# A change to a kernel

A Trainium2 kernel in raw Bass. Each change is traced through the code before it is run; then its result is given, and at the end why.

## The kernel

This version passes the check below. Parts that the changes do not touch are left out, as marked.

~~~python
from contextlib import ExitStack
import concourse.bass as bass
# ... lines 3 to 8 stand in the diff
P = 128
D = 64
K = 3
A = 3
TN = 125
LN_EPS = 1e-5
SIGMA_EPS = 1e-14
def gnn_kernel(nc, x, src, dst, attr, g, mu, sigma, root_w, bias, w_self1, w_neigh1, b1,
               w_self2, w_neigh2, b2, out):
    N = x.shape[0]
    E = src.shape[0]
    NT = N // TN
    NB = E // P
    CH = 125
    BC = NB // CH
    SB = 5
    NS = BC // SB
# ... lines 26 to 33 stand in the diff
            return ctx.enter_context(nc.sbuf_tensor(name, shape, dt))
        def ps(name, shape):
# ... lines 36 to 57 stand in the diff
        pidx = sb("pidx", [P, 1])
        ident = sb("ident", [P, P])
        later = sb("later", [P, P])
        tile_base = sb("tile_base", [P, NT])
        span = sb("span", [P, 2])
        spi = sb("spi", [P, 2], I32)
        sq_t = sb("sq_t", [P, 2])
# ... lines 65 to 72 stand in the diff
        w2 = sb("w2", [P, D])
        rcount = sb("rcount", [P, NT])
# ... lines 75 to 80 stand in the diff
        s_src = sem("s_src")
        s_attr = sem("s_attr")
        s_const = sem("s_const")
# ... lines 84 to 90 stand in the diff
        s_wt = sem("s_wt")
        s_wp = sem("s_wp")
# ... lines 93 to 126 stand in the diff
            last = 2 * D if n == 0 else 0
            def group(c, s, i):
                if n:
                    own = 0 if n == 1 else 2 * D
                    act.wait_ge(passes[n]["done"], 1)
                    act.wait_ge(e["tr"], c + 1)
                    act.copy(cat[0:TN, s, :, 0:D],
                             acc[0:TN, bass.ds(c * GT, GT), own:own + D]).then_inc(e["cata"], 1)
                act.wait_ge(e["tr"], c + 3)
# ... lines 136 to 142 left out
            if n == 0:
                act.wait_ge(e["finv"], 1)
                act.activation(f[:, :, 2 * D:3 * D], f[:, :, 0:D], ACT.Silu).then_inc(e["fina"], 1)
            if n != 1:
                act.wait_ge(e["finv"], 2)
                act.activation(f[:, :, D:2 * D], f[:, :, 0:D], ACT.Square).then_inc(e["fina"], 1)
                act.wait_ge(e["finv"], 3)
                act.activation(stat[0:TN, 2, :], stat[0:TN, 1, :], ACT.Sqrt, bias=eps_t[0:TN, :],
                               scale=1.0 / D).then_inc(e["fina"], 1)
        def epilogue_dve(dve, n, link):
            e, m = epis[n], passes[n]
# ... lines 154 to 160 stand in the diff
                dve.wait_ge(e["tr"], c + 1)
                if n == 0:
                    nc.vector.tensor_tensor(cat[0:TN, s, :, 0:K * D], acc[0:TN, bass.ds(c * GT, GT), 0:K * D],
                                            rc[:, :, None].broadcast_to([TN, GT, K * D]), ALU.mult).then_inc(e["catv"], 1)
                    dve.wait_ge(e["tr"], c + 3)
                    nc.vector.tensor_copy(catT[:, s, 1], ptr[s][1][:, 0:GT * TN].rearrange("p (t q) -> p t q", t=GT)).then_inc(e["evv"], 1)
                else:
                    nc.vector.tensor_tensor(cat[0:TN, s, :, D:2 * D], acc[0:TN, bass.ds(c * GT, GT), D:2 * D],
                                            rc[:, :, None].broadcast_to([TN, GT, D]), ALU.mult).then_inc(e["catv"], 1)
# ... lines 170 to 179 left out
                nc.vector.tensor_scalar(c, c, 0.0, None, ALU.max).then_inc(e["fin"], 1)
# ... lines 181 to 184 left out
                nc.vector.tensor_tensor(a, a, b, ALU.add).then_inc(e["finv"], 1)
                dve.wait_ge(e["fina"], 1)
                link(nc.vector.tensor_tensor(a, b, c, ALU.add))
            else:
                link(nc.vector.tensor_tensor(a, a, b, ALU.add))
                dve.sem_inc(e["finv"], 1)
            link(nc.vector.tensor_reduce(stat[0:TN, 0, :], a, AX_X, ALU.add))
            link(nc.vector.tensor_scalar(stat[0:TN, 0, :], stat[0:TN, 0, :], 1.0 / D, None, ALU.mult))
            nc.vector.tensor_tensor(a, a, stat[0:TN, 0, :, None].broadcast_to([TN, NT, D]), ALU.subtract).then_inc(e["finv"], 1)
            dve.wait_ge(e["fina"], 2 if n == 0 else 1)
            dve.wait_ge(e["finv"], 2)
            nc.vector.tensor_reduce(stat[0:TN, 1, :], b, AX_X, ALU.add).then_inc(e["finv"], 1)
# ... lines 197 to 202 stand in the diff
            sp.dma_start(dst_nat.bitcast(I32), nat(dst)).then_inc(s_load, 16)
            sp.dma_start(attr_nat.rearrange("p e a -> p (e a)"),
                         attr.rearrange("(q e) a -> q (e a)", q=CH)).then_inc(s_attr, 16)
            sp.dma_start(src_nat.bitcast(I32), nat(src)).then_inc(s_src, 16)
            for h in range(2):
                sp.dma_start(w0[h * D:(h + 1) * D, 0, :], g[:, h * D:(h + 1) * D]).then_inc(s_wt, 16)
            sp.dma_start(w0[0:D, 1, :], g[:, 2 * D:3 * D]).then_inc(s_wt, 16)
            sp.dma_start(w0[D:P, 1, :], root_w).then_inc(s_wt, 16)
# ... lines 211 to 216 stand in the diff
                sp.wait_ge(e["tr"], c + 1)
                sp.wait_ge(e["keep"], c + 1)
                sp.dma_start(cat[0:TN, s, :, 3 * D:4 * D],
                             xg[:, bass.ds(c * GT, GT), :]).then_inc(e[f"x{s}"], 16)
# ... lines 221 to 228 stand in the diff
        @block.gpsimd
        def _(pool):
            nc.gpsimd.iota(iota[:], pattern=[[1, P]], base=0, channel_multiplier=0,
                           allow_small_or_imprecise_dtypes=True).then_inc(s_const, 1)
            nc.gpsimd.iota(pidx[:], pattern=[[1, 1]], base=0, channel_multiplier=1,
# ... lines 234 to 254 stand in the diff
            act.dma_start(musig[:, 1, :], sigma.rearrange("k a -> (k a)").partition_broadcast(P)).then_inc(s_pre, 16)
            for j, b in enumerate((bias, b1, b2)):
                act.dma_start(bias_t[:, j, :], b.partition_broadcast(P)).then_inc(s_wt, 16)
            act.wait_ge(s_attr, 16)
            act.wait_ge(s_v, 1)
            for j in range(K * A):
                if j:
                    act.wait_ge(s_sq, 2 * j)
                act.activation(sq_nat, attr_nat[:, :, j % A], ACT.Square,
# ... lines 264 to 318 stand in the diff
                def group(c, s, i):
                    if n:
                        pe.wait_ge(e["cata"], c + 1)
                    else:
                        pe.wait_ge(e[f"x{s}"], 16 * (i + 1))
                    pe.wait_ge(e["catv"], c + 1)
                    for h in range(len(weights)):
                        for t in range(GT):
                            mm = pe.transpose(ptr[s][h][:, t * TN:(t + 1) * TN],
# ... lines 328 to 333 left out
                    for t in range(GT):
                        for h in range(len(weights)):
                            mm = pe.matmul(pout[s][0:TN, t * D:(t + 1) * D], catT[:, s, h, t, :], weights[h],
# ... lines 337 to 340 left out
        def _(dve):
            chain = [0]
            def link(ins):
                chain[0] += 1
                ins.then_inc(s_v, 1)
                dve.wait_ge(s_v, chain[0])
# ... lines 347 to 351 left out
            dve.wait_ge(s_const, 3)
            nc.vector.tensor_scalar(consts[:, 2, :], consts[:, 1, :], SIGMA_EPS, -2.0, ALU.add, ALU.mult)
            nc.vector.memset(eps_t[:], LN_EPS)
            link(nc.vector.tensor_scalar(ident[:], iota[:], pidx[:, 0:1], None, ALU.is_equal))
            nc.vector.reciprocal(consts[:, 3, :], consts[:, 2, :])
            link(nc.vector.tensor_scalar(later[:], iota[:], pidx[:, 0:1], None, ALU.is_gt))
            dve.wait_ge(s_load, 16)
# ... lines 359 to 364 stand in the diff
                if a == 0:
                    nc.vector.tensor_scalar(w_nat[:, k, :], sq_nat, consts[0:CH, 3, j:j + 1], None,
                                            ALU.mult).then_inc(s_sq, 1)
# ... lines 368 to 373 stand in the diff
            link(nc.vector.tensor_scalar(sq_t[0:CH], span[0:CH], 1.0 / TN, None, ALU.mult))
            link(nc.vector.tensor_copy(spi[0:CH], sq_t[0:CH]))
            link(nc.vector.tensor_copy(sq_t[0:CH], spi[0:CH]))
            for _ in range(1):
                link(nc.vector.scalar_tensor_tensor(fix[0:CH], sq_t[0:CH], float(TN), span[0:CH], ALU.mult, ALU.is_gt))
# ... lines 379 to 382 left out
            link(nc.vector.tensor_copy(win[0:CH, 0:1], sq_t[0:CH, 0:1]))
            link(nc.vector.tensor_tensor(win[0:CH, 1:2], sq_t[0:CH, 1:2], sq_t[0:CH, 0:1], ALU.subtract))
            nc.vector.tensor_scalar(win[0:CH, 1:2], win[0:CH, 1:2], 1.0, None, ALU.add).then_inc(s_wp, 1)
            for n, (f, k, m) in enumerate(evs):
# ... lines 387 to 424 stand in the diff
                        for t in range(NS):
                            nc.vector.tensor_tensor(
                                onehot[:, t, :, 0:TN],
# ... lines 428 to 445 stand in the diff
def kernel(**inputs):
    import numpy as np
    import concourse.bacc as bacc
    from concourse.bass_utils import run_bass_kernel_spmd
    nc = bacc.Bacc("TRN2", target_bir_lowering=False, num_devices=1)
    arrays, args = {}, []
    for name in _INS:
        a = np.ascontiguousarray(inputs[name])
        arrays[f"in_{name}"] = a
        args.append(nc.dram_tensor(f"in_{name}", a.shape, mybir.dt.from_np(a.dtype), kind="ExternalInput").ap())
    shape = arrays["in_x"].shape
    args.append(nc.dram_tensor("out", shape, F32, kind="ExternalOutput").ap())
# ... lines 458 to 460 left out
~~~

## The check

Each version is built for the chip and then run in the instruction-level simulator with its race detector on. The run must end, and the outputs must be finite and agree with the reference within bounds. A version can fail by a data race, a semaphore race, a deadlock, NaN or inf, wrong values, a read of memory that it has not written, or a refusal by the build. The simulator fills memory that was never written with NaN and refuses most reads of bytes that still belong to an earlier tile.

## Change 1, to the kernel above

~~~diff
--- before.py
+++ after.py
@@ -3,6 +3,9 @@
 from concourse import mybir
 F32 = mybir.dt.float32
 I32 = mybir.dt.int32
+I16 = mybir.dt.int16
+F16 = mybir.dt.float16
+BF16 = mybir.dt.bfloat16
 ALU = mybir.AluOpType
 ACT = mybir.ActivationFunctionType
 AX_X = mybir.AxisListType.X
@@ -26,8 +29,29 @@
     GT = 4
     NG = NT // GT
     assert NT * TN == N and NB * P == E and CH * BC == NB and NS * SB == BC and NG * GT == NT
+    PC = 50
+    PB = PC * BC
+    PAD = 3
+    GN = 5
+    TG = TN // GN
+    PAIRS = CH // 2
+    GP = 21
+    NGT = TN * GP
+    SQ = N // TN
+    CW = SQ * GN
+    KEY = 512
+    EXACT = 2048
+    SAFE = EXACT // (2 * P)
+    HALF = SQ // 2
+    MOST = 60
+    STORED = MOST + -(-2 * PAIRS // TG)
+    LP = (CH - PC) // 2
+    assert CW <= KEY and NGT >= PAIRS * (TG * NT // PAIRS + 2) and (LP + 1) * 2 > CH - PC
     AW = K * D + 1
     table1 = nc.dram_tensor("table_x1", [N, D], F32).ap()
+    w_dram = nc.dram_tensor("edge_weights", [P, K, NB], F32).ap()
+    group_dram = nc.dram_tensor("group_table", [2, NGT], I32).ap()
+    counts = nc.dram_tensor("counts", [STORED, TN, SQ, P], F16).ap()
     table2 = nc.dram_tensor("table_h", [N, D], F32).ap()
     with ExitStack() as ctx:
         def sb(name, shape, dt=F32):
@@ -36,22 +60,50 @@
             return ctx.enter_context(nc.psum_tensor(name, shape, F32))
         def sem(name):
             return ctx.enter_context(nc.semaphore(name))
-        src_col = sb("src_col", [P, NB], I32)
-        dst_col = sb("dst_col", [P, NB])
-        w_col = sb("w_col", [P, K, NB])
+        src_col = sb("src_col", [P, NB], I16)
+        dst_col = sb("dst_col", [P, NB], I16)
+        w_now = sb("w_now", [P, 2, K, BC])
+        key_col = sb("key_col", [P, PB + PAD])
+        sp_col = sb("sp_col", [P, PB + PAD])
         acc = sb("acc", [P, NT, AW])
         gath = sb("gath", [P, 2, BC, D])
-        wgath = sb("wgath", [P, BC, AW])
+        wide = sb("wide", [P, SQ * K * D // 2])
+        wgath = wide[:, 0:BC * AW].rearrange("p (b a) -> p b a", b=BC)
+        w_col = wide[:, 0:K * NB].rearrange("p (k b) -> p k b", k=K)
+        split = wide[:].bitcast(BF16).rearrange("p (s k d) -> p s k d", s=SQ, k=K)
+        tile_a = sb("tile_a", [P, SQ, P], F16)
+        cell_oh = sb("cell_oh", [P, 2, KEY], F16)
+        sp_oh = sb("sp_oh", [P, 2, P], F16)
+        iota_h = sb("iota_h", [P, KEY], F16)
+        zero_h = sb("zero_h", [P, P], F16)
+        key_base = sb("key_base", [P, 1])
+        group_first = sb("group_first", [P, GP + 1])
+        below = sb("below", [P, GP + 1])
+        gtab = sb("gtab", [P, 3, GP])
+        gtab_i = sb("gtab_i", [P, 2, GP], I32)
+        cell_max = sb("cell_max", [P, 2])
+        bad_col = sb("bad_col", [P, 1])
+        row = sb("row", [1, 3, P])
+        num = sb("num", [1, 8])
+        num_i = sb("num_i", [1, 8], I32)
+        dense_sum = sb("dense_sum", [P, D])
         onehot = sb("onehot", [P, NS, SB, P])
         idx = sb("idx", [P, 2, BC], I32)
         local = sb("local", [P, BC])
         acc_flat = acc[:].rearrange("p t a -> p (t a)")
         attr_nat = acc_flat[0:CH, 0:A * BC * P].rearrange("p (e a) -> p e a", a=A)
         w_nat = acc_flat[0:CH, A * BC * P:2 * A * BC * P].rearrange("p (k e) -> p k e", k=K)
-        dst_nat = wgath[:].rearrange("p b a -> p (b a)")[0:CH, 0:BC * P]
-        src_nat = gath[:].rearrange("p s b d -> p (s b d)")[0:CH, 0:BC * P]
+        ab = tile_a[:].rearrange("p s d -> p (s d)").bitcast(F32)
+        dst_nat = ab[0:CH, 0:BC * P]
+        src_nat = ab[0:CH, BC * P:2 * BC * P]
         sq_nat = onehot[:].rearrange("p n b c -> p (n b c)")[0:CH, 0:BC * P]
-        assert 2 * A * BC * P <= NT * AW and BC * P <= BC * AW
+        t_nat = [wide[0:CH, j * BC * P:(j + 1) * BC * P] for j in range(3)]
+        gflat = gath[:].rearrange("p s b d -> p (s b d)")
+        first_dst = gflat[0:TN, 0:PB]
+        unused = gflat[0:TN, BC * P // 2:BC * P // 2 + PB]
+        group_tab = acc[TN:TN + 1].rearrange("o t a -> o (t a)")[:, 0:2 * NGT].bitcast(I32) \
+            .rearrange("o (j g) -> o j g", j=2)
+        assert 2 * A * BC * P <= NT * AW and PB <= BC * P // 2
         musig = sb("musig", [P, 2, K * A])
         consts = sb("consts", [P, 4, K * A])
         iota = sb("iota", [P, P])
@@ -65,8 +117,9 @@
         fix = sb("fix", [P, 2])
         win = sb("win", [P, 2])
         win_tab = sb("win_tab", [1, 3, P], I32)
-        cat = sb("cat", [P, 2, GT, 2 * P])
-        catT = sb("catT", [P, 2, 2, GT, TN])
+        cat = wide[:, 0:2 * GT * 2 * P].rearrange("p (s t c) -> p s t c", s=2, t=GT)
+        catT = onehot[:].rearrange("p n b c -> p (n b c)")[:, 0:4 * GT * TN] \
+            .rearrange("p (s h t q) -> p s h t q", s=2, h=2, t=GT)
         bias_t = sb("bias_t", [P, 3, D])
         w0 = sb("w0", [P, 2, D])
         w1 = sb("w1", [P, D])
@@ -75,6 +128,7 @@
         stat = sb("stat", [P, 4, NT])
         eps_t = sb("eps_t", [P, 1])
         sums = ps("sums", [P, 512])
+        cells = ps("cells", [P, 512])
         ptr = [[ps(f"ptr{s}{h}", [P, 512]) for h in range(2)] for s in range(2)]
         pout = [ps(f"pout{s}", [P, 512]) for s in range(2)]
         s_load = sem("s_load")
@@ -84,7 +138,21 @@
         s_pre = sem("s_pre")
         s_sq = sem("s_sq")
         s_wexp = sem("s_wexp")
-        s_nat = [sem(f"s_nat{f}") for f in range(5)]
+        s_nat = [sem(f"s_nat{f}") for f in range(7)]
+        s_wdram = sem("s_wdram")
+        s_first = sem("s_first")
+        s_gdram = sem("s_gdram")
+        s_gtab = sem("s_gtab")
+        s_base = sem("s_base")
+        s_cready = sem("s_cready")
+        s_cused = sem("s_cused")
+        s_cells = sem("s_cells")
+        s_evac = sem("s_evac")
+        s_aout = sem("s_aout")
+        s_cmax = sem("s_cmax")
+        s_start = sem("s_start")
+        s_flag = sem("s_flag")
+        s_high = sem("s_high")
         s_tr = sem("s_tr")
         s_evv = sem("s_evv")
         s_eva = sem("s_eva")
@@ -93,34 +161,47 @@
         s_tab = sem("s_tab")
         s_v = sem("s_v")
         s_table = sem("s_table")
-        passes = []
-        for p in range(3):
-            passes.append({k: sem(f"s{p}_{k}") for k in (
-                "idx", "gath0", "gath1", "gfree", "wg", "local", "oh", "ohused", "added", "done")})
-        epis = []
-        for p in range(3):
-            epis.append({k: sem(f"e{p}_{k}") for k in (
-                "x0", "x1", "cata", "catv", "tr", "eva", "evv", "mm", "z", "keep", "fin", "finv", "fina", "seq")})
+        common = ("idx", "gath0", "gath1", "gfree", "local", "oh", "ohused", "added")
+        sage = ("done", "a0", "a1", "afree0", "afree1", "dense", "split", "splitv")
+        passes = [{k: sem(f"s{p}_{k}") for k in common + more} for p, more in enumerate((
+            ("wg", "w0", "w1", "done"), sage, sage, (), ()))]
+        common = ("catv", "tr", "eva", "mm", "z", "fin")
+        epis = [{k: sem(f"e{p}_{k}") for k in common + more} for p, more in enumerate((
+            ("x0", "x1", "evv", "keep", "finv", "fina"), ("cata",), ("cata", "finv", "fina")))]
         s_out = sem("s_out")
         s_tick = sem("s_tick")
+        s_tickv = sem("s_tickv")
         block = ctx.enter_context(nc.Block())
-        FIELDS = 5
+        FIELDS = 7
         EV = [(k, min(4, BC - k)) for k in range(0, BC, 4)]
         evs = [(f, k, m) for f in range(FIELDS) for k, m in EV]
-        nats = [src_nat, dst_nat] + [w_nat[:, k, :] for k in range(K)]
-        cols = [src_col[:], dst_col[:]] + [w_col[:, k, :] for k in range(K)]
+        nats = [src_nat, dst_nat, t_nat[2][0:PC], t_nat[0][0:PC]] + [w_nat[:, k, :] for k in range(K)]
+        cols = [src_col[:], dst_col[:], key_col[:, 0:PB], sp_col[:, 0:PB]] + [w_col[:, k, :] for k in range(K)]
+        firsts = [pout[0], pout[1], cells]
         banks = [ptr[0][0], ptr[0][1], ptr[1][0], ptr[1][1]]
-        def pairs(eng, n, body):
+        def pairs(eng, n, body, after=None):
             with eng.Fori(0, n // 2, 1) as i:
                 body(i * 2, 0, i)
                 body(i * 2 + 1, 1, i)
+                if after:
+                    after()
             if n % 2:
                 body(n - 1, 0, n // 2)
+        def counter(eng, name):
+            r = eng.alloc_register(name)
+            eng.reg_mov(r, 0)
+            return r
+        def within(v, lo, hi, why):
+            return nc.s_assert_within(v, lo, hi, skip_runtime_bounds_check_because=why)
+        def number(eng, j, lo, hi):
+            return eng.value_load(num_i[0:1, j:j + 1], min_val=lo, max_val=hi)
+        T_N, Q2, Q3, BAD = range(4)
         tables = [x, table1, table2]
         def evacuate(eng, n, f, k, m, done):
             eng.wait_ge(s_tr, n + 1)
             o = cols[f].rearrange("p (q k) -> p k q", k=BC)[:, k:k + m, :]
-            i = banks[n % 4][:, 0:m * CH].rearrange("p (k q) -> p k q", k=m)
+            nq = nats[f].shape[0]
+            i = banks[n % 4][:, 0:m * nq].rearrange("p (k q) -> p k q", k=m)
             (eng.copy if eng is nc.scalar else eng.tensor_copy)(o, i).then_inc(done, 1)
         def epilogue_act(act, n):
             e = epis[n]
@@ -154,7 +235,7 @@
             if n == 0:
                 link(nc.vector.tensor_scalar(rcount[0:TN, :], acc[0:TN, :, K * D], 1.0, None, ALU.max))
                 link(nc.vector.reciprocal(rcount[0:TN, :], rcount[0:TN, :]))
-            for free in ("tr", "z", "keep"):
+            for free in ("tr", "z", "keep")[:3 if n == 0 else 2]:
                 dve.sem_inc(e[free], 2)
             def group(c, s, i):
                 rc = rcount[0:TN, bass.ds(c * GT, GT)]
@@ -197,6 +278,36 @@
             dve.wait_ge(e["fina"], 3 if n == 0 else 2)
             link(nc.vector.reciprocal(stat[0:TN, 3, :], stat[0:TN, 2, :]))
             nc.vector.tensor_tensor(a, a, stat[0:TN, 3, :, None].broadcast_to([TN, NT, D]), ALU.mult).then_inc(e["fin"], 1)
+        def load_counts(sp, m):
+            sp.wait_ge(s_flag, 2)
+            with sp.If(number(sp, BAD, 0, 1) < 1):
+                sp.wait_ge(m["split"], 1)
+                n = number(sp, T_N, 1, MOST)
+                with sp.Fori(0, n, 1) as t:
+                    for h in range(2):
+                        sp.wait_ge(m[f"afree{h}"], t + 1)
+                        sp.dma_start(tile_a[0:TN, h * HALF:(h + 1) * HALF, :],
+                                     counts[bass.ds(t, 1), :, h * HALF:(h + 1) * HALF, :]
+                                     .rearrange("o p s d -> (o p) s d")).then_inc(m[f"a{h}"], 16)
+        def split_act(act, n):
+            m = passes[n + 1]
+            feat = (acc[0:TN, :, 0:D], acc[0:TN, :, 2 * D:3 * D])[n]
+            rest = acc[0:TN, :, D:2 * D]
+            act.wait_ge(epis[n]["fin"], 1)
+            act.sem_inc(m["split"], 1)
+            for k in range(K):
+                if k:
+                    act.wait_ge(m["splitv"], k)
+                act.copy(split[0:TN, :, k, :], feat if k == 0 else rest).then_inc(m["split"], 1)
+        def split_dve(n, link):
+            m, e = passes[n], nc.vector
+            feat = (acc[0:TN, :, 0:D], acc[0:TN, :, 2 * D:3 * D])[n - 1]
+            rest = acc[0:TN, :, D:2 * D]
+            for k in range(K - 1):
+                e.wait_ge(m["split"], k + 2)
+                e.tensor_tensor(rest, feat if k == 0 else rest, split[0:TN, :, k, :], ALU.subtract).then_inc(m["splitv"], 1)
+                e.wait_ge(m["splitv"], k + 1)
+            e.wait_ge(m["split"], K + 1)
         @block.sync
         def _(sp):
             nat = lambda a: a.rearrange("(q e) -> q e", q=CH)
@@ -211,6 +322,19 @@
             for t, a, b in ((w1, w_self1, w_neigh1), (w2, w_self2, w_neigh2)):
                 sp.dma_start(t[0:D, :], a).then_inc(s_wt, 16)
                 sp.dma_start(t[D:P, :], b).then_inc(s_wt, 16)
+            sp.wait_ge(s_evv, (len(evs) + 1) // 2)
+            sp.wait_ge(s_eva, len(evs) // 2)
+            sp.dma_start(w_dram, w_col).then_inc(s_wdram, 16)
+            sp.wait_ge(s_gtab, 1)
+            for j in range(2):
+                sp.dma_start(group_dram[j].rearrange("(q g) -> q g", q=TN), gtab_i[0:TN, j, :]).then_inc(s_gdram, 16)
+            sp.wait_ge(s_gdram, 32)
+            sp.dma_start(group_tab, group_dram.rearrange("(o j) g -> o j g", o=1)).then_inc(s_gdram, 16)
+            sp.wait_ge(s_wdram, 16)
+            def load_w(c, s, i):
+                sp.wait_ge(passes[0]["gfree"], c + 1)
+                sp.dma_start(w_now[:, s], w_dram[:, :, bass.ds(c * BC, BC)]).then_inc(passes[0][f"w{s}"], 16)
+            pairs(sp, CH, load_w)
             xg = x.rearrange("(t p) d -> p t d", p=TN)
             e = epis[0]
             def load_x(c, s, i):
@@ -221,8 +345,10 @@
             pairs(sp, NG, load_x)
             sp.wait_ge(epis[0]["fin"], 1)
             sp.dma_start(table1.rearrange("(t p) d -> p t d", p=TN), acc[0:TN, :, 0:D]).then_inc(s_table, 16)
+            load_counts(sp, passes[1])
             sp.wait_ge(epis[1]["fin"], 1)
             sp.dma_start(table2.rearrange("(t p) d -> p t d", p=TN), acc[0:TN, :, 2 * D:3 * D]).then_inc(s_table, 16)
+            load_counts(sp, passes[2])
             sp.wait_ge(epis[2]["fin"], 1)
             sp.dma_start(out.rearrange("(t p) d -> p t d", p=TN), acc[0:TN, :, 0:D]).then_inc(s_out, 16)
             sp.wait_ge(s_out, 16)
@@ -234,21 +360,29 @@
                            allow_small_or_imprecise_dtypes=True).then_inc(s_const, 1)
             nc.gpsimd.iota(tile_base[:], pattern=[[TN, NT]], base=0, channel_multiplier=0,
                            allow_small_or_imprecise_dtypes=True).then_inc(s_const, 1)
-            pool.wait_ge(s_const, 3)
-            for n, m in enumerate(passes):
-                if n:
-                    pool.wait_ge(s_table, 16 * n)
+            nc.gpsimd.iota(group_first[0:TN, :], pattern=[[GN, GP + 1]], base=0, channel_multiplier=GN * GP,
+                           allow_small_or_imprecise_dtypes=True).then_inc(s_const, 1)
+            nc.gpsimd.iota(iota_h[:], pattern=[[1, KEY]], base=0, channel_multiplier=0,
+                           allow_small_or_imprecise_dtypes=True).then_inc(s_const, 1)
+            def gather_chunks(m, n, first, many):
                 def gather(c, s, i):
+                    pool.wait_ge(m["gfree"], c + 1)
+                    pool.sem_inc(s_tick, 1)
+                    nc.gpsimd.tensor_copy(idx[:, s, :], src_col[:, bass.ds((c + first) * BC, BC)]).then_inc(m["idx"], 1)
                     pool.wait_ge(m["idx"], c + 1)
-                    pool.sem_inc(s_tick, 1)
-                    pool.wait_ge(m["gfree"], c + 1)
                     pool.sem_inc(s_tick, 1)
                     for b in range(BC):
                         pool.indirect_dma_start(
                             out=gath[:, s, b, :], out_offset=None, in_=tables[n],
                             in_offset=bass.IndirectOffsetOnAxis(ap=idx[:, s, b:b + 1], axis=0),
                         ).then_inc(m[f"gath{s}"], 16)
-                pairs(pool, CH, gather)
+                pairs(pool, many, gather)
+            gather_chunks(passes[0], 0, 0, CH)
+            for n in (1, 2):
+                pool.wait_ge(s_table, 16 * n)
+                with pool.If(number(pool, BAD, 0, 1) > 0):
+                    gather_chunks(passes[2 + n], n, 0, PC)
+                gather_chunks(passes[n], n, PC, CH - PC)
         @block.scalar
         def _(act):
             act.dma_start(musig[:, 0, :], mu.rearrange("k a -> (k a)").partition_broadcast(P)).then_inc(s_pre, 16)
@@ -264,55 +398,140 @@
                                bias=consts[0:CH, 0, j:j + 1]).then_inc(s_sq, 1)
             act.wait_ge(s_sq, 2 * K * A)
             for k in range(K):
-                act.activation(w_nat[:, k, :], w_nat[:, k, :], ACT.Exp).then_inc(s_nat[2 + k], 1)
+                act.activation(w_nat[:, k, :], w_nat[:, k, :], ACT.Exp).then_inc(s_nat[4 + k], 1)
             for n, (f, k, m) in enumerate(evs):
                 if n % 2:
                     evacuate(act, n, f, k, m, s_eva)
             act.wait_ge(s_evv, (len(evs) + 1) // 2)
             act.wait_ge(s_eva, len(evs) // 2)
-            for n, m in enumerate(passes):
-                def copy_idx(c, s, i):
-                    act.wait_ge(m["gfree"], c + 1)
-                    act.copy(idx[:, s, :], src_col[:, bass.ds(c * BC, BC)]).then_inc(m["idx"], 1)
-                pairs(act, CH, copy_idx)
+            act.wait_ge(s_start, 1)
+            column, tile_no, group_no = (counter(act, x) for x in ("column", "tile_no", "group_no"))
+            def store_groups():
+                q2 = number(act, Q2, 1, NGT // PAIRS)
+                with act.Fori(0, q2, 1):
+                    g = within(act.snap(group_no), 0, NGT, "as many groups as PAIRS * q2")
+                    j = within(act.snap(column), 0, TN - GN, "cleared at the end of a tile")
+                    act.wait_ge(s_cells, g + 1)
+                    act.copy(tile_a[0:TN, :, bass.ds(j, GN)],
+                             cells[0:TN, 0:CW].rearrange("p (s j) -> p s j", j=GN)).then_inc(s_evac, 1)
+                    act.reg_add(group_no, group_no, 1)
+                    act.reg_add(column, column, GN)
+                    with act.If(j >= TN - GN):
+                        t = within(act.snap(tile_no), 0, STORED - 1, "as many tiles as groups / TG")
+                        act.wait_ge(s_evac, g + 2)
+                        act.dma_start(counts[bass.ds(t, 1)].rearrange("o p s d -> (o p) s d"),
+                                      tile_a[0:TN]).then_inc(s_aout, 16)
+                        act.wait_ge(s_aout, t * 16 + 16)
+                        act.reg_mov(column, 0)
+                        act.reg_add(tile_no, tile_no, 1)
+            with act.Fori(0, PAIRS, 1):
+                store_groups()
+            for n in range(3):
                 epilogue_act(act, n)
+                if n < 2:
+                    split_act(act, n)
         @block.tensor
         def _(pe):
             pe.wait_ge(s_v, 4)
+            pe.wait_ge(s_nat[1], 1)
+            for k in range(BC):
+                t = pe.matmul(firsts[k // 10][0:TN, k % 10 * PC:(k % 10 + 1) * PC],
+                              dst_nat[0:PC, k * P:k * P + 1].broadcast_to([PC, TN]), ident[0:PC, 0:PC],
+                              start=True, stop=True)
+            t.then_inc(s_first, 1)
             for n, (f, k, m) in enumerate(evs):
                 if k == 0:
                     pe.wait_ge(s_nat[f], 1)
                 if n >= 4:
                     pe.wait_ge(s_eva if n % 2 else s_evv, (n - 4) // 2 + 1)
                 for j in range(m):
-                    t = pe.transpose(banks[n % 4][:, j * CH:(j + 1) * CH],
-                                     nats[f][:, (k + j) * P:(k + j + 1) * P], ident[0:CH, 0:CH])
+                    nq = nats[f].shape[0]
+                    t = pe.transpose(banks[n % 4][:, j * nq:(j + 1) * nq],
+                                     nats[f][:, (k + j) * P:(k + j + 1) * P], ident[0:nq, 0:nq])
                 t.then_inc(s_tr, 1)
             pe.wait_ge(s_wp, 1)
-            for j, (c, r) in enumerate(((0, ident), (1, ident), (1, later))):
-                t = pe.matmul(sums[0:1, j * P:j * P + CH], win[0:CH, c:c + 1], r[0:CH, 0:CH], start=True, stop=True)
+            for o, c, r in ((sums[0:1, 0:P], win[0:CH, 0:1], ident), (sums[0:1, P:2 * P], win[0:CH, 1:2], ident),
+                            (sums[0:1, 2 * P:3 * P], win[0:CH, 1:2], later), (sums[0:1, 3 * P:4 * P], sq_t[0:CH, 1:2], ident),
+                            (cells[0:1, 0:P], span[0:CH, 0:1], ident), (cells[0:1, P:2 * P], span[0:CH, 1:2], ident),
+                            (cells[0:1, 2 * P:3 * P], bad_col[0:CH, :], ident)):
+                t = pe.matmul(o[:, 0:CH], c, r[0:CH, 0:CH], start=True, stop=True)
             t.then_inc(s_wp, 1)
             pe.wait_ge(s_tab, 1)
-            for n, m in enumerate(passes):
+            windows, adds, pair_no, group_no, tile_no = (
+                counter(pe, x) for x in ("pe_windows", "pe_adds", "pe_pairs", "pe_groups", "pe_tiles"))
+            def sum_chunks(m, n, first, number_of, after=None):
                 width = AW if n == 0 else D
+                pe.reg_mov(windows, 0)
+                pe.reg_mov(adds, 0)
                 def chunk(c, s, i):
-                    many = pe.value_load(win_tab[0:1, 1, bass.ds(c, 1)], min_val=1, max_val=NT)
-                    before = pe.value_load(win_tab[0:1, 2, bass.ds(c, 1)], min_val=0, max_val=NT * CH)
-                    with pe.Fori(0, many, 1) as w:
-                        k = before + w
+                    many = pe.value_load(win_tab[0:1, 1, bass.ds(c + first, 1)], min_val=1, max_val=NT)
+                    with pe.Fori(0, many, 1):
+                        w = within(pe.snap(windows), 0, NT * CH, "windows so far")
                         if n:
                             pe.wait_ge(m[f"gath{s}"], 16 * BC * (i + 1))
-                        pe.wait_ge(m["added"], k + 1)
+                        pe.wait_ge(m["added"], within(pe.snap(adds), 0, NT * CH, "sums so far") + 1)
                         for t in range(NS):
                             if n == 0:
                                 pe.wait_ge(m["wg"], c * NS + t + 1)
-                            pe.wait_ge(m["oh"], k * NS + t + 1)
+                            pe.wait_ge(m["oh"], w * NS + t + 1)
                             for b in range(SB):
                                 moving = wgath[:, t * SB + b, :] if n == 0 else gath[:, s, t * SB + b, :]
                                 mm = pe.matmul(sums[0:TN, 0:width], onehot[:, t, b, 0:TN], moving,
                                                start=(t == 0 and b == 0), stop=(t == NS - 1 and b == SB - 1))
                             mm.then_inc(m["ohused"], 1)
-                pairs(pe, CH, chunk)
+                        pe.reg_add(windows, windows, 1)
+                        pe.reg_add(adds, adds, 1)
+                pairs(pe, number_of, chunk, after)
+            pe.wait_ge(s_gdram, 48)
+            pe.wait_ge(s_start, 1)
+            def count_groups():
+                q2 = number(pe, Q2, 1, NGT // PAIRS)
+                with pe.Fori(0, q2, 1):
+                    g = within(pe.snap(group_no), 0, NGT - 1, "as many groups as PAIRS * q2")
+                    n2 = pe.value_load(group_tab[0:1, 1, bass.ds(g, 1)], min_val=1, max_val=PB)
+                    pe.wait_ge(s_evac, g + 1)
+                    pe.wait_ge(s_cready, within(pe.snap(pair_no), 0, PB + NGT, "pairs so far") * 4 + 2)
+                    pe.matmul(cells[0:TN, 0:CW], zero_h[:, 0:TN], iota_h[:, 0:CW], start=True, stop=False)
+                    with pe.Fori(0, n2, 1):
+                        k = within(pe.snap(pair_no), 0, PB + NGT, "pairs so far")
+                        for u in range(2):
+                            pe.wait_ge(s_cready, k * 4 + 2 * u + 2)
+                            pe.matmul(cells[0:TN, 0:CW], sp_oh[:, u, 0:TN], cell_oh[:, u, 0:CW],
+                                      start=False, stop=False).then_inc(s_cused, 1)
+                        pe.reg_add(pair_no, pair_no, 1)
+                    pe.matmul(cells[0:TN, 0:CW], zero_h[:, 0:TN], iota_h[:, 0:CW],
+                              start=False, stop=True).then_inc(s_cells, 1)
+                    pe.reg_add(group_no, group_no, 1)
+            for n in range(3):
+                m = passes[n]
+                def dense_tiles():
+                    q3 = number(pe, Q3, 1, NT // LP + 2)
+                    tiles = number(pe, T_N, 0, MOST)
+                    with pe.Fori(0, q3, 1):
+                        t = within(pe.snap(tile_no), 0, NT, "tiles so far")
+                        with pe.If(t < tiles):
+                            pe.wait_ge(m["split"], 4)
+                            pe.wait_ge(m["added"], within(pe.snap(adds), 0, NT * CH, "sums so far") + 1)
+                            for h in range(2):
+                                pe.wait_ge(m[f"a{h}"], t * 16 + 16)
+                                for q in range(HALF * h, HALF * h + HALF):
+                                    mm = pe.matmul(cells[:, 0:K * D], tile_a[0:TN, q, :], split[0:TN, q, :, :],
+                                                   start=(q == 0), stop=(q == SQ - 1))
+                                mm.then_inc(m[f"afree{h}"], 1)
+                            pe.reg_add(adds, adds, 1)
+                            pe.reg_add(tile_no, tile_no, 1)
+                if n == 0:
+                    sum_chunks(m, n, 0, CH, count_groups)
+                    pe.wait_ge(m["done"], 1)
+                    pe.wait_ge(s_evac, within(pe.snap(group_no), 0, NGT, "groups so far") + 1)
+                    pe.matmul(cells[0:1, 0:TN], cell_max[0:TN, 0:1], ident[0:TN, 0:TN],
+                              start=True, stop=True).then_inc(s_high, 1)
+                else:
+                    pe.wait_ge(s_flag, 2)
+                    with pe.If(number(pe, BAD, 0, 1) > 0):
+                        sum_chunks(passes[2 + n], n, 0, PC)
+                    pe.reg_mov(tile_no, 0)
+                    sum_chunks(m, n, PC, CH - PC, dense_tiles)
                 e = epis[n]
                 pe.wait_ge(s_wt, 16 * 11)
                 weights = [[w0[:, 0, :], w0[:, 1, :]], [w1[:]], [w2[:]]][n]
@@ -359,6 +578,24 @@
             nc.vector.tensor_copy(dst_nat, dst_nat.bitcast(I32)).then_inc(s_nat[1], 1)
             dve.wait_ge(s_src, 16)
             nc.vector.tensor_copy(src_nat, src_nat.bitcast(I32)).then_inc(s_nat[0], 1)
+            d0, d1, d2 = (t[0:PC] for t in t_nat)
+            whole = d1.bitcast(I16)[:, 0:BC * P]
+            dve.wait_ge(s_nat[1], 1)
+            dve.wait_ge(s_nat[0], 1)
+            v, w = dst_nat[0:PC], src_nat[0:PC]
+            link(nc.vector.tensor_scalar(whole, v, 0.25, 1.0 / GN, ALU.add, ALU.mult))
+            link(nc.vector.scalar_tensor_tensor(d0, whole, -float(GN), v, ALU.mult, ALU.add))
+            link(nc.vector.tensor_scalar(d0, d0, 0.0, None, ALU.is_lt))
+            link(nc.vector.tensor_tensor(d2, whole, d0, ALU.subtract))
+            link(nc.vector.scalar_tensor_tensor(d2, d2, float(KEY - GN), v, ALU.mult, ALU.add))
+            link(nc.vector.tensor_scalar(whole, w, 0.25, 1.0 / TN, ALU.add, ALU.mult))
+            link(nc.vector.scalar_tensor_tensor(d0, whole, -float(TN), w, ALU.mult, ALU.add))
+            link(nc.vector.scalar_tensor_tensor(d2, whole, float(GN), d2, ALU.mult, ALU.add))
+            link(nc.vector.tensor_scalar(d1, d0, 0.0, None, ALU.is_lt))
+            link(nc.vector.scalar_tensor_tensor(d2, d1, -float(GN), d2, ALU.mult, ALU.add))
+            link(nc.vector.scalar_tensor_tensor(d0, d1, float(TN), d0, ALU.mult, ALU.add))
+            for f in (2, 3):
+                dve.sem_inc(s_nat[f], 1)
             for j in range(K * A):
                 k, a = divmod(j, A)
                 dve.wait_ge(s_sq, 2 * j + 1)
@@ -368,6 +605,25 @@
                 else:
                     nc.vector.scalar_tensor_tensor(w_nat[:, k, :], sq_nat, consts[0:CH, 3, j:j + 1],
                                                    w_nat[:, k, :], ALU.mult, ALU.add).then_inc(s_sq, 1)
+            dve.wait_ge(s_sq, 2 * K * A)
+            fall = sq_nat[:, 0:BC * P - 1]
+            link(nc.vector.tensor_tensor(fall, dst_nat[:, 0:BC * P - 1], dst_nat[:, 1:BC * P], ALU.is_gt))
+            link(nc.vector.tensor_reduce(bad_col[0:CH], fall, AX_X, ALU.max))
+            dve.wait_ge(s_first, 1)
+            for j in range(0, BC, 10):
+                c = min(10, BC - j) * PC
+                nc.vector.tensor_copy(first_dst[:, j * PC:j * PC + c], firsts[j // 10][0:TN, 0:c])
+            dve.wait_ge(s_const, 5)
+            link(nc.vector.memset(gtab[:], 0.0))
+            for j in range(GP + 1):
+                link(nc.vector.tensor_scalar(unused, first_dst, group_first[0:TN, j:j + 1], None, ALU.is_lt,
+                                             ALU.add, accum_out=below[0:TN, j:j + 1]))
+            link(nc.vector.tensor_scalar(below[0:TN, :], below[0:TN, :], -1.0, 0.0, ALU.add, ALU.max))
+            lo_b, hi_b = below[0:TN, 0:GP], below[0:TN, 1:GP + 1]
+            link(nc.vector.tensor_tensor(gtab[0:TN, 1, :], hi_b, lo_b, ALU.subtract))
+            link(nc.vector.tensor_scalar(gtab[0:TN, 1, :], gtab[0:TN, 1, :], 0.5, 1.1, ALU.mult, ALU.add))
+            link(nc.vector.tensor_copy(gtab_i[0:TN, 0, :], lo_b))
+            nc.vector.tensor_copy(gtab_i[0:TN, 1, :], gtab[0:TN, 1, :]).then_inc(s_gtab, 1)
             dve.wait_ge(s_nat[1], 1)
             nc.vector.tensor_reduce(span[0:CH, 0:1], dst_nat, AX_X, ALU.min)
             link(nc.vector.tensor_reduce(span[0:CH, 1:2], dst_nat, AX_X, ALU.max))
@@ -387,38 +643,95 @@
                 if n % 2 == 0:
                     evacuate(dve, n, f, k, m, s_evv)
             dve.wait_ge(s_wp, 2)
-            nc.vector.tensor_copy(win_tab[0:1, :, 0:CH], sums[0:1, 0:3 * P].rearrange("o (j c) -> o j c", j=3)[:, :, 0:CH]).then_inc(s_tab, 1)
+            link(nc.vector.tensor_copy(win_tab[0:1, :, 0:CH],
+                                       sums[0:1, 0:3 * P].rearrange("o (j c) -> o j c", j=3)[:, :, 0:CH]))
+            link(nc.vector.tensor_copy(row[0:1, :, 0:CH],
+                                       cells[0:1, 0:3 * P].rearrange("o (j c) -> o j c", j=3)[:, :, 0:CH]))
+            link(nc.vector.tensor_reduce(num[0:1, 4:5], sums[0:1, 3 * P:3 * P + PC], AX_X, ALU.max))
+            link(nc.vector.tensor_scalar(num[0:1, 0:1], num[0:1, 4:5], 1.0, None, ALU.add))
+            link(nc.vector.tensor_scalar(num[0:1, 7:8], num[0:1, 0:1], float(MOST), None, ALU.is_gt))
+            link(nc.vector.tensor_scalar(num[0:1, 0:1], num[0:1, 0:1], float(MOST), None, ALU.min))
+            link(nc.vector.tensor_scalar(num[0:1, 1:2], num[0:1, 0:1], float(TG) / PAIRS, 1.3, ALU.mult, ALU.add))
+            link(nc.vector.tensor_scalar(num[0:1, 2:3], num[0:1, 0:1], 1.0 / LP, 1.3, ALU.mult, ALU.add))
+            link(nc.vector.tensor_tensor(row[0:1, 0, 0:CH - 1], row[0:1, 1, 0:CH - 1], row[0:1, 0, 1:CH], ALU.is_gt))
+            link(nc.vector.tensor_reduce(num[0:1, 5:6], row[0:1, 0, 0:CH - 1], AX_X, ALU.max))
+            link(nc.vector.tensor_reduce(num[0:1, 6:7], row[0:1, 2, 0:CH], AX_X, ALU.max))
+            link(nc.vector.tensor_tensor(num[0:1, 3:4], num[0:1, 5:6], num[0:1, 6:7], ALU.max))
+            link(nc.vector.tensor_tensor(num[0:1, 3:4], num[0:1, 3:4], num[0:1, 7:8], ALU.max))
+            link(nc.vector.tensor_copy(num_i[0:1, 0:3], num[0:1, 0:3]))
+            nc.vector.tensor_copy(num_i[0:1, 3:4], num[0:1, 3:4]).then_inc(s_tab, 1)
             dve.wait_ge(s_tab, 1)
             dve.wait_ge(s_evv, (len(evs) + 1) // 2)
             dve.wait_ge(s_eva, len(evs) // 2)
-            for n, m in enumerate(passes):
+            nc.vector.memset(key_col[:, PB:PB + PAD], -1.0)
+            nc.vector.memset(sp_col[:, PB:PB + PAD], 0.0)
+            nc.vector.memset(tile_a[:, :, TN:P], 0.0)
+            nc.vector.memset(zero_h[:], 0.0)
+            nc.vector.memset(key_base[:], 0.0)
+            link(nc.vector.memset(cell_max[:], 0.0))
+            dve.sem_inc(s_start, 1)
+            dve.sem_inc(s_evac, 1)
+            dve.sem_inc(s_cused, 2)
+            dve.sem_inc(s_base, 1)
+            dve.sem_inc(s_cmax, 1)
+            dve.wait_ge(s_gdram, 48)
+            dve.wait_ge(s_wdram, 16)
+            adds, windows, pair_no, group_no, tile_no, high_no = (
+                counter(dve, x) for x in ("adds", "windows", "pairs", "groups", "tiles", "high"))
+            def one_hots():
+                q2 = number(dve, Q2, 1, NGT // PAIRS)
+                with dve.Fori(0, q2, 1):
+                    g = within(dve.snap(group_no), 0, NGT - 1, "as many groups as PAIRS * q2")
+                    b0 = dve.value_load(group_tab[0:1, 0, bass.ds(g, 1)], min_val=0, max_val=PB - 1)
+                    n2 = dve.value_load(group_tab[0:1, 1, bass.ds(g, 1)], min_val=1, max_val=PB)
+                    with dve.Fori(0, n2, 1) as j:
+                        dve.wait_ge(s_base, g + 1)
+                        k = within(dve.snap(pair_no), 0, PB + NGT, "pairs so far")
+                        for u in range(2):
+                            b = within(b0 + j * 2 + u, 0, PB + PAD - 1, "the last block of a group, and two more")
+                            dve.wait_ge(s_cused, k * 2 + u + 1)
+                            nc.vector.tensor_scalar(sp_oh[:, u, 0:TN], iota_h[:, 0:TN], sp_col[:, bass.ds(b, 1)],
+                                                    None, ALU.is_equal).then_inc(s_cready, 1)
+                            nc.vector.tensor_scalar(cell_oh[:, u, 0:CW], iota_h[:, 0:CW], key_base[:],
+                                                    key_col[:, bass.ds(b, 1)], ALU.add, ALU.is_equal).then_inc(s_cready, 1)
+                        dve.reg_add(pair_no, pair_no, 1)
+                    with dve.If(n2 > SAFE):
+                        h = within(dve.snap(high_no), 0, NGT, "at most one to a group") * 2
+                        dve.wait_ge(s_cells, g + 1)
+                        dve.wait_ge(s_cmax, h + 1)
+                        nc.vector.tensor_reduce(cell_max[0:TN, 1:2], cells[0:TN, 0:CW], AX_X, ALU.max).then_inc(s_cmax, 1)
+                        dve.wait_ge(s_cmax, h + 2)
+                        nc.vector.tensor_tensor(cell_max[0:TN, 0:1], cell_max[0:TN, 0:1], cell_max[0:TN, 1:2],
+                                                ALU.max).then_inc(s_cmax, 1)
+                        dve.reg_add(high_no, high_no, 1)
+                    dve.wait_ge(s_cready, within(dve.snap(pair_no), 0, PB + NGT, "pairs so far") * 4)
+                    nc.vector.tensor_scalar(key_base[:], key_base[:], float(KEY), None, ALU.add).then_inc(s_base, 1)
+                    dve.reg_add(group_no, group_no, 1)
+            def add_chunks(m, n, first, number_of, after=None):
                 lo, width = (0, AW) if n == 0 else (D, D)
-                if n == 0:
-                    nc.vector.memset(wgath[:, :, K * D:AW], 1.0)
-                for _ in range(2):
-                    dve.sem_inc(m["gfree"], 1)
-                nc.vector.memset(acc[0:TN, :, lo:lo + width], 0.0).then_inc(m["added"], 1)
+                dve.reg_mov(windows, 0)
+                dve.reg_mov(adds, 0)
+                dve.sem_inc(m["gfree"], 2)
+                dve.sem_inc(m["added"], 1)
                 def chunk(c, s, i):
-                    first = dve.value_load(win_tab[0:1, 0, bass.ds(c, 1)], min_val=0, max_val=NT - 1)
-                    many = dve.value_load(win_tab[0:1, 1, bass.ds(c, 1)], min_val=1, max_val=NT)
-                    before = dve.value_load(win_tab[0:1, 2, bass.ds(c, 1)], min_val=0, max_val=NT * CH)
+                    tile0 = dve.value_load(win_tab[0:1, 0, bass.ds(c + first, 1)], min_val=0, max_val=NT - 1)
+                    many = dve.value_load(win_tab[0:1, 1, bass.ds(c + first, 1)], min_val=1, max_val=NT)
                     if n == 0:
+                        dve.wait_ge(m[f"w{s}"], 16 * (i + 1))
                         dve.wait_ge(m[f"gath{s}"], 16 * BC * (i + 1))
                         for t in range(NS):
                             sl = slice(t * SB, (t + 1) * SB)
-                            w = w_col[:, :, bass.ds(c * BC + t * SB, SB)].rearrange("p k b -> p b k")
-                            wg = nc.vector.tensor_tensor(
+                            w = w_now[:, s, :, sl].rearrange("p k b -> p b k")
+                            nc.vector.tensor_tensor(
                                 wgath[:, sl, 0:K * D].rearrange("p b (k d) -> p b k d", k=K),
                                 gath[:, s, sl, :][:, :, None, :].broadcast_to([P, SB, K, D]),
-                                w[:, :, :, None].broadcast_to([P, SB, K, D]), ALU.mult)
-                            wg.then_inc(m["wg"], 1)
-                        dve.wait_ge(m["wg"], NS * (c + 1))
+                                w[:, :, :, None].broadcast_to([P, SB, K, D]), ALU.mult).then_inc(m["wg"], 1)
+                        dve.wait_ge(m["wg"], c * NS + NS)
                         dve.sem_inc(m["gfree"], 1)
                     with dve.Fori(0, many, 1) as w:
-                        k = before + w
-                        tile = nc.s_assert_within(first + w, 0, NT - 1,
-                                                  skip_runtime_bounds_check_because="first + many <= NT")
-                        nc.vector.tensor_scalar(local[:], dst_col[:, bass.ds(c * BC, BC)],
+                        k = within(dve.snap(windows), 0, NT * CH, "windows so far")
+                        tile = within(tile0 + w, 0, NT - 1, "tile0 + many <= NT")
+                        nc.vector.tensor_scalar(local[:], dst_col[:, bass.ds((c + first) * BC, BC)],
                                                 tile_base[:, bass.ds(tile, 1)], None,
                                                 ALU.subtract).then_inc(m["local"], 1)
                         dve.wait_ge(m["local"], k + 1)
@@ -428,18 +741,62 @@
                                 iota[:, None, 0:TN].broadcast_to([P, SB, TN]),
                                 local[:, t * SB:(t + 1) * SB, None].broadcast_to([P, SB, TN]),
                                 ALU.is_equal).then_inc(m["oh"], 1)
-                        dve.wait_ge(m["ohused"], NS * (k + 1))
-                        dve.wait_ge(m["added"], k + 1)
+                        dve.wait_ge(m["ohused"], k * NS + NS)
+                        dve.wait_ge(m["added"], within(dve.snap(adds), 0, NT * CH, "sums so far") + 1)
                         a = acc[0:TN, bass.ds(tile, 1), lo:lo + width].rearrange("p t d -> p (t d)")
                         nc.vector.tensor_tensor(a, sums[0:TN, 0:width], a, ALU.add).then_inc(m["added"], 1)
+                        dve.reg_add(windows, windows, 1)
+                        dve.reg_add(adds, adds, 1)
                     if n:
-                        dve.wait_ge(m["added"], before + many + 1)
+                        dve.wait_ge(m["ohused"], within(dve.snap(windows), 0, NT * CH, "windows so far") * NS)
                         dve.sem_inc(m["gfree"], 1)
-                pairs(dve, CH, chunk)
-                total = dve.value_load(win_tab[0:1, 2, CH - 1:CH], min_val=0, max_val=NT * CH) + \
-                    dve.value_load(win_tab[0:1, 1, CH - 1:CH], min_val=1, max_val=NT)
-                dve.wait_ge(m["added"], total + 1)
+                pairs(dve, number_of, chunk, after)
+                dve.wait_ge(m["added"], within(dve.snap(adds), 0, NT * CH, "sums so far") + 1)
+                dve.sem_inc(s_tickv, 1)
+            for n in range(3):
+                m = passes[n]
+                def dense_adds():
+                    q3 = number(dve, Q3, 1, NT // LP + 2)
+                    tiles = number(dve, T_N, 0, MOST)
+                    with dve.Fori(0, q3, 1):
+                        t = within(dve.snap(tile_no), 0, NT, "tiles so far")
+                        with dve.If(t < tiles):
+                            tile = within(t, 0, NT - 1, "below tiles")
+                            dve.wait_ge(m["afree1"], t + 2)
+                            dve.wait_ge(m["added"], within(dve.snap(adds), 0, NT * CH, "sums so far") + 1)
+                            nc.vector.tensor_reduce(dense_sum[0:TN, :],
+                                                    cells[0:TN, 0:K * D].rearrange("p (k d) -> p d k", k=K),
+                                                    AX_X, ALU.add).then_inc(m["dense"], 1)
+                            dve.wait_ge(m["dense"], t + 1)
+                            a = acc[0:TN, bass.ds(tile, 1), D:2 * D].rearrange("p t d -> p (t d)")
+                            nc.vector.tensor_tensor(a, a, dense_sum[0:TN, :], ALU.add).then_inc(m["added"], 1)
+                            dve.reg_add(adds, adds, 1)
+                            dve.reg_add(tile_no, tile_no, 1)
+                if n == 0:
+                    link(nc.vector.memset(wgath[:, :, K * D:AW], 1.0))
+                    link(nc.vector.memset(acc[0:TN, :, :], 0.0))
+                    add_chunks(m, n, 0, CH, one_hots)
+                else:
+                    split_dve(n, link)
+                    link(nc.vector.memset(acc[0:TN, :, D:2 * D], 0.0))
+                    for h in range(2):
+                        dve.sem_inc(m[f"afree{h}"], 1)
+                    with dve.If(number(dve, BAD, 0, 1) > 0):
+                        add_chunks(passes[2 + n], n, 0, PC)
+                    dve.reg_mov(tile_no, 0)
+                    add_chunks(m, n, PC, CH - PC, dense_adds)
                 dve.sem_inc(m["done"], 1)
+                if n == 0:
+                    dve.wait_ge(s_high, 1)
+                    link(nc.vector.tensor_reduce(num[0:1, 5:6], cells[0:1, 0:TN], AX_X, ALU.max))
+                    link(nc.vector.scalar_tensor_tensor(num[0:1, 3:4], num[0:1, 5:6], float(EXACT), num[0:1, 3:4],
+                                                        ALU.is_gt, ALU.max))
+                    link(nc.vector.tensor_scalar(num[0:1, 6:7], num[0:1, 3:4], -1.0, 1.0, ALU.mult, ALU.add))
+                    link(nc.vector.tensor_tensor(num[0:1, 0:1], num[0:1, 0:1], num[0:1, 6:7], ALU.mult))
+                    nc.vector.tensor_copy(num_i[0:1, 0:1], num[0:1, 0:1]).then_inc(s_flag, 1)
+                    dve.wait_ge(s_flag, 1)
+                    link(nc.vector.tensor_copy(num_i[0:1, 3:4], num[0:1, 3:4]))
+                    dve.sem_inc(s_flag, 1)
                 epilogue_dve(dve, n, link)
 _INS = ["x", "src", "dst", "edge_attr_3", "L0_gnn_g", "L0_gnn_mu", "L0_gnn_sigma", "L0_gnn_root_w", "L0_gnn_bias",
         "L1_gnn_W_self1", "L1_gnn_W_neigh1", "L1_gnn_b1", "L1_gnn_W_self2", "L1_gnn_W_neigh2", "L1_gnn_b2"]
~~~

### Trace

1. The diff, hunk by hunk.
   - Constants, and the DRAM tensors `w_dram`, `group_dram`, `counts`.
   - Buffers: `src_col` and `dst_col` become I16. `wide` carries `wgath`, `w_col`, `split`, `t_nat` and `cat`. `tile_a` carries `dst_nat` and `src_nat`, `onehot` carries `catT`, and `acc` partition 125 carries `group_tab`.
   - New PSUM bank `cells`; new semaphores; five `passes`; smaller `epis`.
   - `evacuate` takes `nq`; new `load_counts`, `split_act`, `split_dve`.
   - SP stores the weights, reloads them per chunk, moves the group table and loads counts.
   - Pool copies `idx` itself and skips the first 50 chunks in passes 1 and 2.
   - ACT evacuates count groups.
   - PE adds first-block, count and dense matmuls.
   - DVE adds keys, the group table, one-hots, dense adds and flags.

2. Sizes. `t_nat` needs 3·BC·128 columns and `wide` has NT·96; `dst_nat` plus `src_nat` need 2·BC·128 floats and `tile_a` has NT·64. NT=80, BC=20 fits both exactly (7680, 5120), and CW=400 ≤ 512. N and E are not printed, so these are working values. Large buffers: `acc` 61760 bytes, `wide` 30720, `tile_a` 20480, `onehot` and `gath` 10240 each, `src_col`/`dst_col` 10000, `key_col`/`sp_col` 8024; with the rest about 170 KB, well below the roughly 208 KiB the Trainium skill's SBUF page gives. PSUM holds `sums`, `cells`, four `ptr` and two `pout`: eight banks.

3. Does `w_col` destroy `t_nat` before it is transposed? Fields 2 and 3 read `t_nat[2]` and `t_nat[0]`; field 4 is the first to write `w_col`. Its evacuation waits for `s_tr` at n+1, after all field 2 and 3 transposes in PE order. The TensorE page states that matmuls complete in program order. `wgath` is memset only after `dve.wait_ge(s_wdram, 16)`. Closed.

4. Are the keys right? For v=7: `whole`=round(1.45)=1, d0=2, no correction, d2=1·507+7=514=512+2. For v=9: `whole`=round(1.85)=2, d0=−1, corrected to 1, giving 516=512+4. The source part adds 5·(src//125), and d0 ends as src%125. Overwriting `whole` through d1 comes after its last read. Closed.

5. Group table. `below` counts block-first destinations under a bound; minus one gives the last such block. With hi−lo=0, 1, 2, 3 the pair count rounds from 1.1, 1.6, 2.1, 2.6 to 1, 2, 2, 3. The furthest block is hi+2, at most 1001, inside the 1003 columns; the tails are filled with −1 and 0. `first_dst` spans 0 to 999 and `unused` 1280 to 2279, hence disjoint. `group_tab` sits on partition 125, outside `w_nat` and the memset of 0:TN. Readers wait for `s_gdram` 48, reached only after the third DMA. Closed.

6. Do the groups cover the dense tiles? Take T_N=33: Q2=33·25/62+1.3=14.6→15, so 62·15=930 groups against 825 needed. Tiles stored: 37, below STORED=65. Q3=33/37+1.3=2.19→2, giving 74 trips against 33. `pairs` calls `after` 62 times for 125 chunks and 37 times for 75, matching PAIRS and LP.

7. Count handshakes. `s_cused` starts at 2: pair 0 waits for 1 and 2, pair 1 for 3 and 4, each met after the same slot's previous matmul. `s_cready` rises 4 per pair; PE waits 4k+2 and 4k+4. `s_base` starts at 1 and DVE waits g+1; `key_base` moves only after `s_cready` reaches all pairs. `s_evac` starts at 1: PE waits g+1, ACT copies, then waits g+2 before the store. The initial increments follow `s_start`; could ACT overtake them? ACT first waits `s_cells`, which PE raises only after `s_evac` was at least 1. Closed.

8. Can ACT and DVE read `cells` together? The branch `dve.If(n2 > SAFE)` reads while ACT may be copying the same bank, which the PSUM page counts as a collision. It needs more than eight pairs in five destinations; with about 160 edges per group, n2 is 1 to 3. A strongly skewed destination list would reach it, and the inputs are unprinted. PE's overwrite is held, because the next `s_cready` follows the finished reduce. A small risk remains.

9. `tile_a` reuse. Evacuation of all fields precedes its memset; columns 125 to 127 are zero; ACT waits `s_aout` before refilling. SP loads it after `split` 1, which ACT raises after its groups and stores. `a{h}` is waited at 16(t+1), and the load of tile t waits `afree{h}` at t+1. DVE waits `afree1` at t+2 and PE waits `added` before rewriting `cells`. Each meets its count.

10. Split order. `split` goes 1, 2, 3, 4; DVE waits 2 and 3 and answers with `splitv` 1 and 2; the final wait for 4 precedes the memset of `acc[..., D:2D]`. The three bf16 parts recover about fp32. Dense operands are fp16 stationary and bf16 moving, both 2-byte; the Trainium skill does not say that mixing them is barred. Column s·5+j agrees with `"p (s j)"`, and row s·125+p with `split`.

11. `cat` and `catT` aliases. ACT's `cat` writes wait for `done`; SP's x loads wait for `tr` and `keep`, which DVE raises after the pass. `catT` writes follow transposes that PE issues after its last one-hot matmul. `split` is written after `fin`. No overlap is left open.

12. Pass loops. `gfree` starts at 2, so chunk 2 waits for 3, given after chunk 0's products or one-hot matmuls finished. `idx` is rewritten after the same wait, when its gathers have landed. PE and DVE count windows alike from zero. Fallback passes 3 and 4 use only common names. `num_i` entry T_N is rewritten before `s_flag` 2, which PE and SP await.

13. Dropped names include `seq`, and `evv`/`keep` for later layers: the printed lines use `evv` and `keep` only for n==0, and the `"keep"` increment is cut likewise. The remaining uses stand in left-out lines.

14. Forecast: no printed line fails for ordinary sorted destinations. The riskiest new access is PE overwriting `cells` between groups, closed by `pe.wait_ge(s_evac, g + 1)`. Residual doubts are mixed matmul dtypes and the skewed-group branch. A pass is expected.

Verdict before the run: it passes the check (chance of passing: 73 in 100).

### Result

The version failed with a data race.

~~~text
PsumBankConflict: PSUM bank conflict (core 0): DVE READ(cells) and the earlier Activation READ(cells) both use PSUM bank 1, partitions 0-31, and nothing orders them: the earlier instruction is Activation instruction #42 and engine DVE is only synchronized with Activation instructions through #41.
Prior Instruction I-1548 : ACT TensorCopy out=[dt.float16@tile_a_set:R[Activation_tmp_1551][[12800, 125], [128, 100], [1, 5]]] in=[dt.float32@cells_set:[[512, 125], [1, 500]]]  update:S[s_evac]++1
Current Instruction I-4228 : DVE TensorReduce wait:S[s_cmax]>=R[DVE_tmp_4225] out=[dt.float32@cell_max_set+1:[[2, 125], [1, 1]]] in=[dt.float32@cells_set:[[512, 125], [1, 500]]] op=AluOpType.max axis=AxisListType.X  update:S[s_cmax]++1
~~~

## Trying a fix

Step 8 found this fault: DVE instruction I-4228 waits for `s_cells` and `s_cmax` but not for ACT copy I-1548, Activation #42, while DVE is ordered only through #41. The repair must count that copy's `s_evac` increment, value g + 2, before the reduce reads bank 1.

~~~diff
--- before.py
+++ after.py
@@ -699,4 +699,5 @@
                         h = within(dve.snap(high_no), 0, NGT, "at most one to a group") * 2
                         dve.wait_ge(s_cells, g + 1)
+                        dve.wait_ge(s_evac, g + 2)
                         dve.wait_ge(s_cmax, h + 1)
                         nc.vector.tensor_reduce(cell_max[0:TN, 1:2], cells[0:TN, 0:CW], AX_X, ALU.max).then_inc(s_cmax, 1)
~~~

With the initial 1, the copy of group g brings `s_evac` to g + 2, so the reduce follows it. ACT needs only `s_cells` for that copy and the preceding store, so no cycle forms. The next copy needs PE matmuls, which wait for one-hots that DVE makes after the reduce; its increment is ordered. Remaining risk: a later fault in the dense passes or left-out lines that this stop hid. Chance of passing: 82 in 100.

The patched version passed the check.

The pass confirms that ordering DVE's reduce after ACT's copy clears the stop, and the check reports no second fault behind it; the patched version was not run on a chip. The patch cures the fault. In the branch it gives up DVE's freedom to reduce before the copy ends. The kept `s_cells` wait is now implied. Making ACT wait for the reduce would also serve, but only in groups that take the branch.

## Why change 1 failed

The PSUM page of the Trainium skill decides this: two engines may not access one bank and quadrant together, reads included. It measured ScalarE and VectorE reads colliding on 20 of 20 executes, mostly with wrong data, so a chip that takes this branch is exposed too (not run). Before the change neither `cells` nor either of the two readers in the message existed. PE's next overwrite stays behind `s_cready`.

The trace in hindsight. Step 8 saw the pair and cited the collision rule, but discounted it because n2 was estimated at 1 to 3 for unprinted inputs. The missing order was visible in print: no wait for that group's ACT copy stands before the reduce. Step 14 then named PE's overwrite as the riskiest access instead.

Step 2's working values were also wrong. The message's access patterns give NT=100 and CW=500; `2 * BC * P` in `tile_a` then allows BC up to 25, an exact fit. Three entries in `firsts` at ten blocks each already hinted at more than 20. With BC=25 the large buffers grow, `acc` to 77200 bytes and `wide` to 38400, still below the limit. Step 5's ranges become 0 to 1249 and 1600 to 2849, with a last block index of 1251 inside 1253 columns. Its disjointness and bounds survive.

To carry over. When a change lets two different engines access the same quadrant of one PSUM bank, even if both only read, look for a wait that orders the two accesses against each other, including inside a branch thought rare. An unordered pair there is a fault in itself, not a risk to be weighed by guessed inputs.
